# A change to a kernel

A Trainium2 kernel in raw Bass for eight cores. Each change is traced through the code before it is run; then its result is given, and at the end why.

## The inputs

From the reference program:

~~~python
kernel_name = 'mk_seq_postln_d1_jaxref_2048_0b6d9c'
~~~

The reference program's inputs, by name, type and shape, before any split over the cores:

~~~text
L0_attn_x: float32 [4, 2048, 2048]
L0_attn_w_q: float32 [2048, 2048]
L0_attn_w_k: float32 [2048, 2048]
L0_attn_w_v: float32 [2048, 2048]
L0_attn_w_o: float32 [2048, 2048]
L0_attn_gate: float32 [1]
L0_attn_memories: float32 [4, 2048, 2048]
L0_attn_memory_norms: float32 [4, 2048]
L0_ffn_w_up: float32 [4096, 2048]
L0_ffn_w_down: float32 [2048, 4096]
~~~

## The kernel

This version passes the check below. Parts that the changes do not touch are left out, as marked.

~~~python
import math
import numpy as np
import ml_dtypes
from contextlib import ExitStack
import concourse.bass as bass
import concourse.mybir as mybir
from concourse.bass_utils import run_bass_kernel_spmd
F32 = mybir.dt.float32
BF16 = mybir.dt.bfloat16
F8 = mybir.dt.float8e4
ALU = mybir.AluOpType
AX = mybir.AxisListType
AF = mybir.ActivationFunctionType
BF = ml_dtypes.bfloat16
D = 2048
S = 2048
M4 = 4
DI = 4096
NCK = 16
NCI = 32
OWN = 1024
CH = 512
ATT_SCALE = float(128) ** -0.5
# ... lines 24 to 26 left out
Q_EPS = 1e-5
NB8 = 8
QUNITS = ([(oc, 0) for oc in range(4)] + [(oc, 1) for oc in range(4)]
          + [(oc, lc) for oc in range(4, NCK) for lc in (0, 1)]
          + [(oc, lc) for oc in range(NCK) for lc in (2, 3)])
# ... lines 32 to 40 stand in the diff
        return [("m", 0, ss) for ss in FIRST_MEM.get(step, [])]
# ... lines 42 to 56 stand in the diff
    xB = dt("xB", [4 * 128, NCK * CH], F32, kind="ExternalInput")
    x_own = dt("x_own", [OWN, D], F32, kind="ExternalInput")
# ... lines 59 to 64 left out
    wupB = dt("wupB", [8 * 128, NCK * CH], F32, kind="ExternalInput")
    wdnB = dt("wdnB", [4 * 128, NCI * CH], F32, kind="ExternalInput")
# ... lines 67 to 73 left out
    wup8 = dt("wup8", [8 * 128, NCK * CH], F8, kind="Internal")
    wdn8 = dt("wdn8", [4 * 128, NCI * CH], F8, kind="Internal")
    x2d = dt("x2d", [OWN, D], F32, kind="Internal")
    sigd = dt("sigd", [NCK * 128, OWN], BF16, kind="Internal")
    root = ExitStack()
    with root:
        def sem(name):
            return root.enter_context(nc.semaphore(name))
        base = (int(nc.sbuf_base) + 31) // 32 * 32
        def tile(name, parts, cols, dtype, at):
            return nc.alloc_sbuf_tensor_at(name, [parts, cols], dtype, offset=base + at)
        idb = tile("idb", 128, 128, BF16, 212544)
        onerf = tile("onerf", 1, 128, F32, 212000)
        onecf = tile("onecf", 128, 1, F32, 211968)
        gb = tile("gb", 128, 2, F32, 211680)
# ... lines 89 to 91 left out
        swpart = tile("swpart", 128, 128, F32, 210816)
        swr = tile("swr", 1, 8, F32, 210464)
        mntf = tile("mntf", 128, NCK * M4, F32, 210176)
        mntb = tile("mntb", 128, NCK * M4, BF16, 210048)
        xTb = tile("xTb", 128, NCK * S, BF16, 0)
        wq = [tile("wq%d" % i, 128, NCK * 128, BF16, (131072 if i < 8 else 32768) + 4096 * i) for i in range(NCK)]
        qT = tile("qT", 128, NCK * OWN, BF16, 98304)
# ... lines 99 to 101 left out
        sig = [tile("sig%d" % i, 128, CH, BF16, 184320 + 1024 * i) for i in range(3)]
        maskb = tile("maskb", 128, 256, BF16, 187392)
        nmax = tile("nmax", 128, 4, F32, 187904)
        den = tile("den", 128, 4, F32, 187936)
        rden = tile("rden", 128, 4, F32, 187968)
# ... lines 107 to 109 left out
        swst = [tile("swst%d" % i, 128, 1024, F32, 188416 + 4096 * i) for i in range(4)]
        rawT = tile("rawT", 4, OWN, F32, 204800)
        kw = tile("kw", 128, NCK * 256, BF16, 131072)
# ... lines 113 to 129 stand in the diff
        xq = tile("xq", 128, D, BF16, 204800)
        xqT = tile("xqT", 128, 8 * D, BF16, 65536)
        wup = [tile("wup%d" % j, 128, NCK * CH, F8, 131072 + 8192 * j if j < 6 else 98304 + 8192 * (j - 6))
               for j in range(8)]
        wdn = [tile("wdn%d" % u, 128, NCI * CH, F8, at) for u, at in enumerate((65536, 81920, 114688, 98304))]
# ... lines 135 to 137 left out
        rq = [tile("rq0", 128, 1024, BF16, 204800), tile("rq1", 128, 1024, BF16, 206848)]
        rqT = [tile("rqT%d" % ss, 128, DI, BF16, 8192 * ss) for ss in range(8)]
# ... lines 140 to 146 stand in the diff
        pm = tile("pm", 128, 16, F32, 209376)
        c8 = [tile("c8_%d" % i, 128, 8, F32, 209440 + 32 * i) for i in range(17)]
        (ve1, sd1, rs1, nb1, mx1, qs1, f1, rm2, hm2, ih2, s2c, hh2, f2, ve2, sd2, rs2, nb2) = c8
        ps_all = root.enter_context(nc.psum_tensor("ps_all", [128, 4096], F32))
        ps = [ps_all[:, i * 512:(i + 1) * 512] for i in range(8)]
        psb_all = ps_all.bitcast(BF16)
        psb = [psb_all[:, i * 1024:(i + 1) * 1024] for i in range(8)]
        v_own, s_own = sem("v_own"), sem("s_own")
        owned = {"v": 0, "s": 0}
        def vset(ins):
            owned["v"] += 1
            ins.then_inc(v_own, 1)
            nc.vector.wait_ge(v_own, owned["v"])
# ... lines 160 to 166 left out
        wq_in = [sem("wq_in%d" % i) for i in range(NCK)]
        k_in, v_in, sig_in = sem("k_in"), sem("v_in"), sem("sig_in")
        sw_in = [sem("sw_in%d" % i) for i in range(4)]
        mem_in = [sem("mem_in%d" % i) for i in range(4)]
# ... lines 171 to 185 stand in the diff
        wo_in = [sem("wo_in%d" % i) for i in range(4)]
        wu_in = [sem("wu_in%d" % i) for i in range(8)]
        wd_in = [sem("wd_in%d" % i) for i in range(4)]
        x2_in = [sem("x2_in%d" % i) for i in range(4)]
        xr_in, x2_st = [sem("xr_in0"), sem("xr_in1")], [sem("x2_st0"), sem("x2_st1")]
        out_st = [sem("out_st%d" % i) for i in range(4)]
        cell_mm, cell_ev = sem("cell_mm"), sem("cell_ev")
        l1a_v, l1_s, l1b_v, x2_s, l1c_v, mag_s, xq_v = (
            sem(n) for n in ("l1a_v", "l1_s", "l1b_v", "x2_s", "l1c_v", "mag_s", "xq_v"))
        xt_in, rt_in = sem("xt_in"), [sem("rt_in0"), sem("rt_in1")]
        s2_v, sq_s, rq_v = (sem(n) for n in ("s2_v", "sq_s", "rq_v"))
        l2a_v, l2_s, l2b_v, ob_s = (sem(n) for n in ("l2a_v", "l2_s", "l2b_v", "ob_s"))
        WO, UP, DN = 0, 32, 96
# ... lines 199 to 236 stand in the diff
                    g.dma_start(xTb[:, lc * 8192 + dq * 2048: lc * 8192 + (dq + 1) * 2048],
                                xB.ap()[lc * 128:(lc + 1) * 128, dq * 2048:(dq + 1) * 2048]
                                ).then_inc(x_in[lc] if lc else x0_in[dq], 16)
# ... lines 240 to 266 left out
                                ).then_inc(mem_in[mem_slot(k)], 16)
            def sigma(dcs):
# ... lines 269 to 278 stand in the diff
            sigma(range(8, 12))
            g.wait_ge(ac_mm, CELL["o", 55, 0] + 1)
            sigma(range(12, 16))
            g.wait_ge(ac_mm, CELL["v", 7, 15] + 1)
# ... lines 283 to 289 left out
            for ht in range(4):
                g.wait_ge(m_mm, (8 * 12, 8 * 13, 8 * 14, 8 * 14)[ht])
                if ht == 3:
                    g.wait_ge(m_ev, 24)
                for dq in range(4):
# ... lines 295 to 307 stand in the diff
                g.wait_ge(x2_s, b + 1)
                g.dma_start(x2d.ap()[b * 128:(b + 1) * 128, :], yb[b % 2][:]).then_inc(x2_st[b % 2], 16)
            for b in range(6):
# ... lines 311 to 313 left out
                g.dma_start(yb[b % 2][:], x_own.ap()[(b + 2) * 128:(b + 3) * 128, :]).then_inc(xr_in[b % 2], 16)
            keep(6)
            g.wait_ge(cell_mm, UP)
# ... lines 317 to 331 stand in the diff
                if ss >= 4:
                    g.wait_ge(out_st[ss % 4], 16)
                g.dma_start(yd[ss % 4][:], x2d.ap()[ss * 128:(ss + 1) * 128, :]).then_inc(x2_in[ss % 4], 16)
        def sync_program(sy):
            for dst, given in ((idb, identb), (onerf, onesrf), (onecf, onescf), (id4, ident4),
# ... lines 337 to 385 stand in the diff
            for i in range(4):
                sy.wait_ge(out_st[i], 32)
        def tensor_program(t):
            def raw(n):
# ... lines 390 to 397 stand in the diff
                    t.wait_ge(q_ev, n - 3)
                if lc:
                    t.wait_ge(x_in[lc], 64)
                for dc in range(NCK):
                    if n == 0 and dc % 4 == 0:
                        t.wait_ge(x0_in[dc // 4], 16)
                    mm = t.matmul(ps[n % 4][:, 0:CH], wq[oc][:, dc * 128:(dc + 1) * 128],
# ... lines 405 to 417 stand in the diff
                dst = free_cell(("k", p, n))
                for dc in range(NCK):
                    mm = t.matmul(dst[:, 0:CH], kw[:, dc * 256 + hip * 128: dc * 256 + hip * 128 + 128],
# ... lines 421 to 423 left out
            def values(p, kb):
                t.wait_ge(v_in, 16 * (p + 1))
                dst = free_cell(("v", p, kb))
                c0 = (kb // 4) * 8192 + (kb % 4) * 128
                for dc in range(NCK):
                    mm = t.matmul(dst[:, 0:256], xTb[:, c0 + dc * CH: c0 + dc * CH + 128],
                                  vw[:, dc * 256:(dc + 1) * 256], start=(dc == 0), stop=(dc == NCK - 1))
                mm.then_inc(ac_mm, 1)
# ... lines 432 to 438 stand in the diff
                    for oc in range(NCK):
                        mm = t.matmul(ps[0][0:1, 0:M4], sbarF[:, oc:oc + 1], mntf[:, oc * M4:(oc + 1) * M4],
                                      start=(oc == 0), stop=(oc == NCK - 1))
                    mm.then_inc(rel_mm, 1)
# ... lines 443 to 452 left out
            def retrieve(k, ss, dst):
                for dc in range(NCK):
                    mm = t.matmul(dst[:, 0:CH], sigT[:, dc * OWN + ss * 128: dc * OWN + (ss + 1) * 128],
                                  memt[mem_slot(k)][:, dc * CH:(dc + 1) * CH],
                                  start=(dc == 0), stop=(dc == NCK - 1))
                return mm
            def scored(step):
                p, h, j = step // 16, step // 8, step % 8
# ... lines 461 to 507 stand in the diff
                    if kind == "k":
# ... lines 509 to 511 left out
                    else:
# ... lines 513 to 531 stand in the diff
                t.wait_ge(m_ev, 32 * (oc // 4 + 1) - 8)
                if oc >= 2:
                    t.wait_ge(t_ev, oc - 1)
                for ss in range(8):
                    c0 = ss * CH + (oc % 4) * 128
# ... lines 537 to 568 left out
            for ss in range(8):
                for ht in range(4):
# ... lines 571 to 573 left out
                    if ss == 0:
                        t.wait_ge(m_ev, 120)
# ... lines 576 to 581 stand in the diff
                    c = UP + 8 * ss + j
                    dst = cell_bank(c)
# ... lines 584 to 603 left out
        def scalar_program(s):
            s.wait_ge(const_in, 112)
            s.activation(rr[0:1, 15:16], gb[0:1, 0:1], AF.Sigmoid).then_inc(g_sig, 1)
            for n in range(NQ):
                s.wait_ge(q_mm, n + 1)
                if n >= 2:
                    s.wait_ge(q_ev, n - 1)
                s.activation(qneg[n % 2][:], ps[n % 4][:, 0:CH], AF.Relu, scale=-1.0).then_inc(q_relu, 1)
                s.wait_ge(q_relu, n + 1)
                s.activation(qexp[n % 2][:], qneg[n % 2][:], AF.Exp, scale=-1.0).then_inc(q_exp, 1)
# ... lines 614 to 620 stand in the diff
                elif kind == "m":
                    s.wait_ge(ac_mm, i + 1)
                    s.activation(acc[0][:, n * CH:(n + 1) * CH], bank[:, 0:CH], AF.Copy,
                                 scale=coefb[:, n * M4:n * M4 + 1]).then_inc(ac_ev, 1)
                    return
                elif kind == "v":
                    dst, given = vv[p % 2][:, n * 256:(n + 1) * 256], bank[:, 0:256]
                elif kind == "o":
# ... lines 629 to 647 stand in the diff
            for n in range(8):
                taken(("k", 0, n))
# ... lines 650 to 661 stand in the diff
                    taken(cells.pop(0))
# ... lines 663 to 676 stand in the diff
                s.activation(sd1[:, b:b + 1], ve1[:, b:b + 1], AF.Sqrt).then_inc(l1_s, 1)
# ... lines 678 to 697 left out
        def vector_program(v):
# ... lines 699 to 725 stand in the diff
            vset(v.tensor_reduce(sbarF[:], sbar[:].rearrange("p (c l) -> p c l", l=4), AX.X, ALU.add))
# ... lines 727 to 732 left out
            vset(v.reduce_max(rr[0:1, 4:5], rr[0:1, 0:M4], AX.X))
            v.tensor_single_scalar(rr[0:1, 5:9], rr[0:1, 0:M4], rr[0:1, 4:5], ALU.subtract).then_inc(rel_v, 1)
            v.wait_ge(rel_exp, 1)
# ... lines 736 to 741 stand in the diff
            vset(v.tensor_single_scalar(coefb[:], ps[3][:, 0:8 * M4], ATT_EPS, ALU.max))
            vset(v.reciprocal(coefb[:], coefb[:]))
# ... lines 744 to 750 left out
            def divided(step):
                c = step % 4
# ... lines 753 to 801 stand in the diff
                cols = slice(oc * OWN, (oc + 1) * OWN)
                v.wait_ge(t_mm, oc + 1)
                v.scalar_tensor_tensor(lsT[:, cols], psb[6 + oc % 2][:, 0:1024], gb[:, 0:1], lsT[:, cols],
                                       ALU.mult, ALU.add).then_inc(t_ev, 1)
            v.wait_ge(ac_ev, len(CELL))
            for i in range(120):
# ... lines 808 to 818 left out
                else:
                    if et:
                        v.wait_ge(t_mm, 4 * et)
                    v.scalar_tensor_tensor(mtok[:, ss * CH:(ss + 1) * CH], ps[i % 6][:, 0:CH], coef, sums,
                                           ALU.mult, ALU.add).then_inc(m_ev, 1)
                if k >= 4 and m == 0 and ss >= 2 and ss % 2 == 0:
# ... lines 825 to 833 stand in the diff
                c = WO + 4 * ss + ht
                y = yb[ss % 2][:, ht * CH:(ht + 1) * CH]
                if ht == 0:
# ... lines 837 to 871 left out
            for ss in range(8):
                for ht in range(4):
# ... lines 874 to 879 stand in the diff
                if j == 0 and ss >= 1:
                    v.wait_ge(sq_s, 4 * ss - 4)
                    v.wait_ge(x2_st[0], 64)
# ... lines 883 to 904 left out
            for ss in range(8):
                for j in range(8):
                    up_cell(ss, j)
                    if ss == 0 and j < 4:
# ... lines 909 to 914 stand in the diff
                y = yd[ss % 4][:, u * CH:(u + 1) * CH]
# ... lines 916 to 950 left out
    other = np.full((128, 128), -1e9 if h == 0 else 0.0)
    return np.concatenate([tri, other], axis=1).astype(BF)
# ... lines 953 to 963 left out
def _blocked(w, width):
    rows, cols = w.shape
    b = w.reshape(rows // 128, 128, cols // width, width).transpose(2, 1, 0, 3)
    return np.ascontiguousarray(b.reshape(cols // width * 128, rows // 128 * width))
def kernel(**inputs):
# ... lines 969 to 971 left out
    shared = {
        "wqB": _blocked(f32("L0_attn_w_q").T, 128),
        "wkB": _blocked(f32("L0_attn_w_k").T, 256),
        "wvB": _blocked(f32("L0_attn_w_v").T, 256),
        "woB": _blocked(f32("L0_attn_w_o").T, CH),
        "wupB": _blocked(f32("L0_ffn_w_up").T, CH),
# ... lines 978 to 986 left out
    for core in range(8):
        h = core % 2
# ... lines 989 to 995 stand in the diff
    outp = np.empty((4, S, D), np.float32)
    for core in range(8):
        outp[core // 2, own_rows(core % 2)] = np.asarray(res.results[core]["out"])
    return outp
~~~

## The check

Each version is built for the chip and then run in the instruction-level simulator with its race detector on. The run must end, and the outputs must be finite and agree with the reference within bounds. A version can fail by a data race, a semaphore race, a deadlock, NaN or inf, wrong values, a read of memory that it has not written, or a refusal by the build. The simulator fills memory that was never written with NaN and refuses most reads of bytes that still belong to an earlier tile. The race detector takes semaphore waits and drains, with what follows from them, as order. Queue order serves between TensorE's matmuls and transposes, except in the row-tile case below; on another engine it does not order a compute instruction's write after an earlier compute instruction's read, whatever the distance. It also counts as data races, when nothing orders them, two engines on one PSUM bank and 32-partition quadrant, reads included; two matmuls from different row tiles of one tiling mode into one bank and quadrant; and two Pool instructions in which different Q7 cores both read or both write the same 16 partitions, the cores being counted from each operand's start partition. A wait on an engine's compute instruction covers its earlier compute instructions. Most reads of SBUF or PSUM bytes last written under another tensor's name are refused, padding included.

## Change 1, to the kernel above

~~~diff
--- before.py
+++ after.py
@@ -32,9 +32,12 @@
 NQ = len(QUNITS)
 NPAIR = 8
 NSTEP = 16 * NPAIR
-MAG_Q, MAG_KV = 48, 14
-SUM_STEP, THR_STEP, PIECE_STEP, LAST_PAIR = 45, 47, 50, 112
-FIRST_MEM = {123: [0], 124: [1], 125: [2], 126: [3], 127: [4], 128: [5], 129: [6, 7]}
+MAG_Q, MAG_KV = 57, 5
+SUM_STEP, THR_STEP, PIECE_STEP = 5, 7, 10
+S_BANKS = ((0, 1), (1, 1), (2, 2), (4, 2), (0, 3), (3, 3), (0, 4), (2, 4))
+LAG = 4
+LAST_PAIR = 112
+FIRST_MEM = {123: [0], 124: [1], 125: [2], 126: [3], 127: [4], 128: [5], 129: [6], 130: [7]}
 def beside(step):
     p, t = divmod(step, 16)
     if step >= NSTEP or (t >= 8 and p == NPAIR - 1):
@@ -42,15 +45,23 @@
     return [("v", p, t), ("v", p, 8 + t)] if t < 8 else [("k", p + 1, t - 8)]
 def cell_order():
     cells = [("k", 0, n) for n in range(8)]
-    for step in range(NSTEP + 2):
+    for step in range(NSTEP + LAG):
         cells += beside(step)
-        if step % 2 and step >= 3:
-            cells.append(("o", (step - 3) // 2, 0))
+        if step % 2 and step > LAG:
+            cells.append(("o", (step - LAG - 1) // 2, 0))
         if step in (SUM_STEP, THR_STEP):
             cells.append(("w", step, 0))
     return {c: i for i, c in enumerate(cells)}
 CELL = cell_order()
-NA, NP = 30, 64
+NA, NM, NP = 48, 64, 128
+def pieces_a(step):
+    return max(0, min(NA, (step - PIECE_STEP + 1) * NA // 98))
+def pieces_m(i):
+    return NA + max(0, min(NM - NA, (i - 2) // 3))
+def mags_m(i):
+    return 64 + max(0, min(64, (i - 5) * 64 // 104))
+def pieces_u(c):
+    return NM + max(0, min(NP - NM, (c - 1) * 64 // 59))
 def build_program():
     nc = bass.Bass("TRN2", target_bir_lowering=False)
     dt = nc.dram_tensor
@@ -113,17 +124,21 @@
         vw = tile("vw", 128, NCK * 256, BF16, 139264)
         kT = [tile("kT0", 128, 2 * S, BF16, 147456), tile("kT1", 128, 2 * S, BF16, 65536)]
         vv = [tile("vv0", 128, 16 * 256, BF16, 155648), tile("vv1", 128, 16 * 256, BF16, 73728)]
-        pt = [tile("pt0", 128, 16 * 256, BF16, 81920), tile("pt1", 128, 16 * 256, BF16, 90112)]
-        pp = [tile("pp%d" % i, 128, S, BF16, 163840 + 4096 * i) for i in range(3)]
+        pt = [tile("pt%d" % i, 128, 16 * 256, BF16, at) for i, at in enumerate((81920, 90112, 176128))]
+        pp = [tile("pp%d" % i, 128, S, BF16, at) for i, at in enumerate((163840, 167936, 172032, 204800))]
         sigT = tile("sigT", 128, NCK * OWN, BF16, 131072)
         ring = (0, 16384, 32768, 188416)
         memt = [tile("mem%d" % i, 128, NCK * CH, BF16, at) for i, at in enumerate(ring)]
         acc = [tile("acc0", 128, 8 * CH, F32, 49152), tile("acc1", 128, 8 * CH, F32, 81920)]
         mtok = tile("mtok", 128, 8 * CH, BF16, 65536)
-        wstA = [tile("wstA0", 128, 2048, F32, 188416), tile("wstA1", 128, 2048, F32, 196608)]
-        wstM = [tile("wstM0", 128, 2048, F32, 163840), tile("wstM1", 128, 2048, F32, 73728)]
-        tnb = tile("tnb", 128, 2048, BF16, 176128)
-        tout = [tile("tout0", 128, 2048, F8, 180224), tile("tout1", 128, 2048, F8, 182272)]
+        staging = []
+        for at in (188416, 163840, 114688):
+            late = 8192 if at == 163840 else 12288
+            staging.append(([tile("wst0_%d" % at, 128, 1024, F32, at), tile("wst1_%d" % at, 128, 1024, F32, at + 4096)],
+                            tile("tnb_%d" % at, 128, 1024, BF16, at + late),
+                            [tile("tout0_%d" % at, 128, 1024, F8, at + late + 2048),
+                             tile("tout1_%d" % at, 128, 1024, F8, at + late + 3072)]))
+        swdn = [tile("swdn%d" % i, 128, 1024, F32, at) for i, at in enumerate((73728, 77824, 176128, 180224))]
         wos = [tile("wos%d" % i, 128, NCK * CH, BF16, 16384 * i) for i in range(4)]
         yb = [tile("yb0", 128, D, F32, 180224), tile("yb1", 128, D, F32, 188416)]
         mag = tile("mag", 128, D, F32, 196608)
@@ -140,7 +155,7 @@
         yd = [tile("yd%d" % i, 128, D, F32, 131072 + 8192 * i) for i in range(4)]
         magc = tile("magc", 128, 1, F32, 208896)
         sw4 = tile("sw4", 128, 4, F32, 208928)
-        swupb, swdnb, thrup, thrdn = (sw4[:, i:i + 1] for i in range(4))
+        swupb, thrup, swdnb, thrdn = (sw4[:, i:i + 1] for i in range(4))
         st1 = tile("st1", 128, 48, F32, 209056)
         mv1 = tile("mv1", 128, 16, F32, 209248)
         mv2 = tile("mv2", 128, 16, F32, 209312)
@@ -171,15 +186,15 @@
         q_mm, q_cp, q_ev, q_relu, q_exp, raw_mm, raw_v = (
             sem(n) for n in ("q_mm", "q_cp", "q_ev", "q_relu", "q_exp", "raw_mm", "raw_v"))
         sig_st = [sem("sig_st%d" % i) for i in range(3)]
-        s_mm, mx_v, p_s, n_v, tb_mm, pt_ev = (
-            sem(n) for n in ("s_mm", "mx_v", "p_s", "n_v", "tb_mm", "pt_ev"))
+        s_mm, mx_v, p_s, n_v = (sem(n) for n in ("s_mm", "mx_v", "p_s", "n_v"))
+        pt_in = [sem("pt_in%d" % i) for i in range(4)]
         ac_mm, ac_ev = sem("ac_mm"), sem("ac_ev")
         g_sig, g_mm, g_v, sw_red = (sem(n) for n in ("g_sig", "g_mm", "g_v", "sw_red"))
         sg_all = sem("sg_all")
         rel_mm, rel_v, rel_exp, wt_v, wt_mm = (sem(n) for n in ("rel_mm", "rel_v", "rel_exp", "wt_v", "wt_mm"))
         rawt_mm, coef_v = sem("rawt_mm"), sem("coef_v")
         m_mm, m_ev = sem("m_mm"), sem("m_ev")
-        swred_v, swsc_v = sem("swred_v"), sem("swsc_v")
+        swred_v, swsc_v, sw_mm = sem("swred_v"), sem("swsc_v"), sem("sw_mm")
         t_mm, t_ev = sem("t_mm"), sem("t_ev")
         wt_in, wt_st = [sem("wt_in0"), sem("wt_in1")], [sem("wt_st0"), sem("wt_st1")]
         th_v = sem("th_v")
@@ -199,38 +214,29 @@
         def bank_of(c):
             return 2 + c % 6
         def piece(i):
-            if i < 32:
-                j, c = divmod(i, 4)
-                return wup8, wupB, j, c * 2048
-            u, c = divmod(i - 32, 8)
-            return wdn8, wdnB, u, c * 2048
-        def pieces_m(i):
-            return NA + max(0, min(NP - NA, (NP - NA) * (i - 4) // 96))
+            if i < 64:
+                j, c = divmod(i, 8)
+                return wup8, wupB, j, c * 1024
+            u, c = divmod(i - 64, 16)
+            return wdn8, wdnB, u, c * 1024
+        def stage_of(i):
+            return staging[0 if i < NA else 1 if i < NM else 2]
         def mem_slot(k):
             return k % 4 if k else 3
         def mem_full(k):
             return 16 * 4 * len([i for i in range(k + 1) if mem_slot(i) == mem_slot(k)])
-        areas, last_in, before = [], {0: -1, 1: -1}, []
+        last_in, score_pieces = [-1] * 6, []
         for step in range(NSTEP):
-            j = step % 8
-            area = (0, 1) if j >= 4 else (step % 2,)
-            areas.append(area)
-            before.append(max(last_in[a] for a in area))
-            for a in area:
-                last_in[a] = step
+            first, number = S_BANKS[step % 8]
+            banks = range(first, first + number)
+            score_pieces.append(sorted(((b, last_in[b]) for b in banks), key=lambda it: it[1]))
+            for b in banks:
+                last_in[b] = step
         def scores(step):
-            n = 128 * (step % 8 + 1)
-            if len(areas[step]) == 2:
-                return ps_all[:, 0:2048].rearrange("p (w c) -> p w c", w=2)[:, :, 0:n]
-            a = areas[step][0] * 1024
-            return ps_all[:, a:a + 1024].rearrange("p (w c) -> p w c", w=2)[:, :, 0:n]
-        pieces_of, piece_end = [], []
-        for step in range(NSTEP):
-            blocks = 2 * (step % 8 + 1)
-            first = piece_end[-1] if piece_end else 0
-            todo = [(s0, min(s0 + 8, blocks)) for s0 in range(0, blocks, 8)]
-            pieces_of.append([(first + i, s0, s1) for i, (s0, s1) in enumerate(todo)])
-            piece_end.append(first + len(todo))
+            a = S_BANKS[step % 8][0] * CH
+            return ps_all[:, a:a + 256 * (step % 8 + 1)]
+        def own_half(cols):
+            return cols.rearrange("p (b w c) -> p b w c", w=2, c=128)[:, :, 0, :]
         def pool_program(g):
             def chunk(lc):
                 for dq in range(4):
@@ -269,10 +275,11 @@
                 for dc in dcs:
                     g.dma_start(sigT[:, dc * OWN:(dc + 1) * OWN], sigd.ap()[dc * 128:(dc + 1) * 128, :]
                                 ).then_inc(sig_in, 16)
-            g.wait_ge(th_v, NA)
+            g.wait_ge(wt_st[0], 16 * (NA // 2))
+            g.wait_ge(wt_st[1], 16 * (NA // 2))
             memory(0)
             for i in range(3):
-                g.wait_ge(sig_st[i], 16 * len(range(i, 32, 3)))
+                g.wait_ge(sig_st[i], 16 * len(range(i, NQ, 3)))
             g.wait_ge(ac_mm, CELL["k", 7, 7] + 1)
             sigma(range(0, 4))
             g.wait_ge(s_mm, LAST_PAIR)
@@ -295,13 +302,13 @@
                     g.dma_start(wos[ht][:, dq * 2048:(dq + 1) * 2048],
                                 woB.ap()[ht * 128:(ht + 1) * 128, dq * 2048:(dq + 1) * 2048]
                                 ).then_inc(wo_in[ht], 16)
-            g.wait_ge(th_v, NP)
-            g.wait_ge(wt_st[0], 16 * (NP // 2))
-            g.wait_ge(wt_st[1], 16 * (NP // 2))
+            g.wait_ge(sw_red, 128)
             for b in range(2):
                 if b:
                     g.wait_ge(m_mm, 120)
                 g.dma_start(yb[b][:], x_own.ap()[b * 128:(b + 1) * 128, :]).then_inc(xr_in[b], 16)
+            g.wait_ge(wt_st[0], 16 * (NM // 2))
+            g.wait_ge(wt_st[1], 16 * (NM // 2))
             for j in range(6):
                 g.dma_start(wup[j][:], wup8.ap()[j * 128:(j + 1) * 128, :]).then_inc(wu_in[j], 16)
             def keep(b):
@@ -317,15 +324,21 @@
             for j in (6, 7):
                 g.dma_start(wup[j][:], wup8.ap()[j * 128:(j + 1) * 128, :]).then_inc(wu_in[j], 16)
             keep(7)
+            def made(n):
+                g.wait_ge(wt_st[0], 16 * (n // 2))
+                g.wait_ge(wt_st[1], 16 * (n // 2))
             g.wait_ge(cell_mm, UP + 32)
+            made(NM + 16)
             g.dma_start(wdn[0][:], wdn8.ap()[0:128, :]).then_inc(wd_in[0], 16)
+            g.wait_ge(cell_mm, UP + 48)
+            made(NM + 24)
+            g.dma_start(wdn[1][:, 0:8192], wdn8.ap()[128:256, 0:8192]).then_inc(wd_in[1], 16)
+            made(NP)
             g.dma_start(wdn[2][:], wdn8.ap()[256:384, :]).then_inc(wd_in[2], 16)
-            g.wait_ge(cell_mm, UP + 48)
-            g.dma_start(wdn[1][:, 0:8192], wdn8.ap()[128:256, 0:8192]).then_inc(wd_in[1], 16)
+            g.wait_ge(x2_st[0], 64)
+            g.wait_ge(x2_st[1], 64)
             g.wait_ge(cell_mm, DN)
             g.dma_start(wdn[1][:, 8192:16384], wdn8.ap()[128:256, 8192:16384]).then_inc(wd_in[1], 16)
-            g.wait_ge(x2_st[0], 64)
-            g.wait_ge(x2_st[1], 64)
             g.dma_start(yd[0][:], x2d.ap()[0:128, :]).then_inc(x2_in[0], 16)
             g.dma_start(wdn[3][:], wdn8.ap()[384:512, :]).then_inc(wd_in[3], 16)
             for ss in range(1, 8):
@@ -337,49 +350,102 @@
                                (maskb, maskc), (mntf, mnB)):
                 sy.dma_start(dst[:], given.ap()).then_inc(const_in, 16)
             sy.dma_start(gb[0:1, 0:1], gate.ap()).then_inc(const_in, 16)
-            for n in range(32):
-                oc, lc = QUNITS[n]
-                sy.wait_ge(q_ev, n + 1)
-                sy.dma_start(sigd.ap()[oc * 128:(oc + 1) * 128, lc * CH:(lc + 1) * CH], sig[n % 3][:]
-                             ).then_inc(sig_st[n % 3], 16)
-            for i in range(128):
+            def fetch_magnitude(i):
                 buf = i % 4
+                if i < 64:
+                    rb, chb = divmod(i, 8)
+                    part, dst = wupB.ap()[rb * 128:(rb + 1) * 128, chb * 1024:(chb + 1) * 1024], swst[buf]
+                else:
+                    rb, chb = divmod(i - 64, 16)
+                    part, dst = wdnB.ap()[rb * 128:(rb + 1) * 128, chb * 1024:(chb + 1) * 1024], swdn[buf]
                 if i >= 4:
                     sy.wait_ge(sw_red, i - 3)
-                if i < 64:
-                    rb, chb = divmod(i, 8)
-                    part = wupB.ap()[rb * 128:(rb + 1) * 128, chb * 1024:(chb + 1) * 1024]
-                else:
-                    rb, chb = divmod(i - 64, 16)
-                    part = wdnB.ap()[rb * 128:(rb + 1) * 128, chb * 1024:(chb + 1) * 1024]
-                sy.dma_start(swst[buf][:], part).then_inc(sw_in[buf], 16)
-            sy.wait_ge(sw_red, 128)
+                sy.dma_start(dst[:], part).then_inc(sw_in[buf], 16)
+            fetched = 0
+            for n, (oc, lc) in enumerate(QUNITS):
+                sy.wait_ge(q_ev, n + 1)
+                sy.dma_start(sigd.ap()[oc * 128:(oc + 1) * 128, lc * 256:(lc + 1) * 256], own_half(sig[n % 3][:])
+                             ).then_inc(sig_st[n % 3], 16)
+                if n >= 20:
+                    while fetched < min(64, 4 + sum(1 + i % 2 for i in range(NQ - 38, n))):
+                        fetch_magnitude(fetched)
+                        fetched += 1
+            while fetched < 64:
+                fetch_magnitude(fetched)
+                fetched += 1
             def fetch(i):
                 kept, given, row, col = piece(i)
-                wst = wstA if i < NA else wstM
-                sy.dma_start(wst[i % 2][:], given.ap()[row * 128:(row + 1) * 128, col:col + 2048]
+                sy.dma_start(stage_of(i)[0][i % 2][:], given.ap()[row * 128:(row + 1) * 128, col:col + 1024]
                              ).then_inc(wt_in[i % 2], 16)
-            fetch(0)
-            fetch(1)
-            for i in range(NP):
+            def store(i):
                 kept, given, row, col = piece(i)
-                if i + 2 == NA:
-                    sy.wait_ge(n_v, NSTEP)
-                    sy.wait_ge(ac_mm, len(CELL))
                 sy.wait_ge(th_v, i + 1)
-                sy.dma_start(kept.ap()[row * 128:(row + 1) * 128, col:col + 2048], tout[i % 2][:]
+                sy.dma_start(kept.ap()[row * 128:(row + 1) * 128, col:col + 1024], stage_of(i)[2][i % 2][:]
                              ).then_inc(wt_st[i % 2], 16)
-                if i + 2 < NP:
-                    fetch(i + 2)
-            for ss in range(8):
+            def turn(step):
+                i, half = divmod(step, 2)
+                blocks = 2 * (step % 8 + 1)
+                sy.wait_ge(n_v, step + 1)
+                if i >= 3:
+                    sy.wait_ge(ac_mm, CELL["o", i - 3, 0] + 1)
+                dst = pt[i % 3][:, 0:blocks * 256].rearrange("p (c w) -> p c w", w=256)
+                sy.dma_start(dst[:, :, half * 128:(half + 1) * 128], pp[step % 4][:, 0:blocks * 128], transpose=True
+                             ).then_inc(pt_in[step % 4], 16)
+            stored = 0
+            for step in range(NSTEP + 1):
+                if step:
+                    turn(step - 1)
+                if step == THR_STEP:
+                    sy.wait_ge(sw_red, 64)
+                    fetch(0)
+                    fetch(1)
+                while stored < pieces_a(step):
+                    store(stored)
+                    if stored + 2 < NA:
+                        fetch(stored + 2)
+                    stored += 1
+            sy.wait_ge(ac_mm, len(CELL))
+            fetch(NA)
+            fetch(NA + 1)
+            for i in range(4):
+                fetch_magnitude(64 + i)
+            fetched = 68
+            for i in range(120):
+                while stored < pieces_m(i):
+                    store(stored)
+                    if stored + 2 < NM:
+                        fetch(stored + 2)
+                    stored += 1
+                while fetched < min(128, mags_m(i) + 4):
+                    fetch_magnitude(fetched)
+                    fetched += 1
+            def turn_x(ss):
                 sy.wait_ge(xq_v, ss + 1)
                 sy.dma_start(xqT[:, ss * D:(ss + 1) * D].rearrange("p (c w) -> p c w", w=128), xq[:], transpose=True
                              ).then_inc(xt_in, 16)
-            for n in range(32):
+            def turn_r(n):
                 ss, k = divmod(n, 4)
                 sy.wait_ge(rq_v, n + 1)
                 sy.dma_start(rqT[ss][:, k * 1024:(k + 1) * 1024].rearrange("p (c w) -> p c w", w=128), rq[n % 2][:],
                              transpose=True).then_inc(rt_in[n % 2], 16)
+            for ss in range(7):
+                turn_x(ss)
+            sy.wait_ge(cell_mm, UP)
+            fetch(NM)
+            fetch(NM + 1)
+            for c in range(64):
+                ss, j = divmod(c, 8)
+                if ss == 0 and j == 3:
+                    turn_x(7)
+                if ss and 1 <= j <= 4:
+                    turn_r(4 * (ss - 1) + j - 1)
+                while stored < pieces_u(c):
+                    store(stored)
+                    if stored + 2 < NP:
+                        fetch(stored + 2)
+                    stored += 1
+            for k in range(4):
+                turn_r(28 + k)
             for ss in range(8):
                 sy.wait_ge(ob_s, ss + 1)
                 sy.dma_start(out.ap()[ss * 128:(ss + 1) * 128, :], yd[ss % 4][:]).then_inc(out_st[ss % 4], 16)
@@ -390,8 +456,8 @@
                 oc, lc = QUNITS[n]
                 t.wait_ge(mn_in, 16)
                 t.wait_ge(q_ev, n + 1)
-                t.matmul(ps[6 + lc][0:M4, 0:CH], mntb[:, oc * M4:(oc + 1) * M4], sig[n % 3][:],
-                         start=(oc == 0), stop=(oc == NCK - 1)).then_inc(raw_mm, 1)
+                t.matmul(ps[4 + lc % 2][0:M4, (lc // 2) * 256:(lc // 2 + 1) * 256], mntb[:, oc * M4:(oc + 1) * M4],
+                         own_half(sig[n % 3][:]), start=(oc == 0), stop=(oc == NCK - 1)).then_inc(raw_mm, 1)
             for n, (oc, lc) in enumerate(QUNITS):
                 t.wait_ge(wq_in[oc], 16)
                 if n >= 4:
@@ -405,13 +471,13 @@
                                   xTb[:, lc * 8192 + dc * CH: lc * 8192 + (dc + 1) * CH],
                                   start=(dc == 0), stop=(dc == NCK - 1))
                 mm.then_inc(q_mm, 1)
-                if 2 <= n < 34:
+                if n >= 2:
                     raw(n - 2)
             def free_cell(cell):
                 i = CELL[cell]
                 if i >= 2:
                     t.wait_ge(ac_ev, i - 1)
-                return ps[4 + i % 2]
+                return ps[6 + i % 2]
             def keys(p, n):
                 hip, st = divmod(n, 4)
                 t.wait_ge(k_in, 16 * (p + 1))
@@ -432,7 +498,8 @@
             for n in range(8):
                 keys(0, n)
                 if n == 1:
-                    t.wait_ge(q_ev, NQ)
+                    raw(NQ - 2)
+                    raw(NQ - 1)
                     t.wait_ge(g_sig, 1)
                     t.matmul(ps[2][:, 0:1], onerf[:, :], rr[0:1, 15:16], start=True, stop=True).then_inc(g_mm, 1)
                     t.wait_ge(sg_all, 1)
@@ -461,47 +528,35 @@
                 n = 128 * (j + 1)
                 if step % 16 == 0:
                     t.wait_ge(ac_ev, CELL["k", p, 7] + 1)
-                if before[step] >= 0:
-                    t.wait_ge(p_s, before[step] + 1)
-                dst = scores(step)
+                first = S_BANKS[j][0]
                 k0 = (h % 2) * S
                 qq = qT[:, h * OWN + j * 128: h * OWN + (j + 1) * 128]
-                for w in range(2):
-                    for c0 in range(0, n, CH):
-                        c1 = min(n, c0 + CH)
-                        t.matmul(dst[:, w, c0:c1], qq, kT[p % 2][:, k0 + w * OWN + c0: k0 + w * OWN + c1],
-                                 start=True, stop=(c1 < n))
-                for w in range(2):
-                    mm = t.matmul(dst[:, w, n - 128:n], idb[:], maskb[:, w * 128:(w + 1) * 128],
-                                  start=False, stop=True)
+                for b, last in score_pieces[step]:
+                    c0 = (b - first) * CH
+                    c1 = min(c0 + CH, 2 * n)
+                    if last >= 0:
+                        t.wait_ge(p_s, last + 1)
+                    mm = t.matmul(ps[b][:, 0:c1 - c0], qq, kT[p % 2][:, k0 + c0: k0 + c1],
+                                  start=True, stop=(c1 < 2 * n))
+                    if c1 == 2 * n:
+                        mm = t.matmul(ps[b][:, c1 - c0 - 256:c1 - c0], idb[:], maskb[:], start=False, stop=True)
                 mm.then_inc(s_mm, 1)
-            def weights_turned(step):
-                n = 128 * (step % 8 + 1)
-                t.wait_ge(n_v, step + 1)
-                for b, s0, s1 in pieces_of[step]:
-                    if b >= 2:
-                        t.wait_ge(pt_ev, b - 1)
-                    for s_ in range(s0, s1):
-                        c0 = (s_ % 2) * n + (s_ // 2) * 128
-                        mm = t.transpose(psb[6 + b % 2][:, (s_ - s0) * 128:(s_ - s0 + 1) * 128],
-                                         pp[step % 3][:, c0:c0 + 128], idb[:])
-                    mm.then_inc(tb_mm, 1)
             def outputs(i):
                 h, two = divmod(i, 4)
                 p = h // 2
                 step = 2 * i + 1
-                t.wait_ge(pt_ev, piece_end[step])
+                for st in (step - 1, step):
+                    t.wait_ge(pt_in[st % 4], 16 * (st // 4 + 1))
                 t.wait_ge(ac_ev, CELL["v", p, 8 + 2 * two + 1] + 1)
                 dst = free_cell(("o", i, 0))
                 blocks = 4 * two + 4
                 for s_ in range(blocks):
-                    kb = (s_ % 2) * 8 + s_ // 2
                     c0 = 0 if s_ < blocks - 2 else 128
-                    mm = t.matmul(dst[:, c0:256], vv[p % 2][:, kb * 256 + (h % 2) * 128: kb * 256 + (h % 2) * 128 + 128],
+                    mm = t.matmul(dst[:, c0:256], vv[p % 2][:, s_ * 256 + (h % 2) * 128: s_ * 256 + (h % 2) * 128 + 128],
                                   pt[i % 2][:, s_ * 256 + c0:(s_ + 1) * 256],
                                   start=(s_ == 0), stop=(s_ == blocks - 1))
                 mm.then_inc(ac_mm, 1)
-            for step in range(NSTEP + 2):
+            for step in range(NSTEP + LAG):
                 if step < NSTEP:
                     scored(step)
                 for kind, p_, n in beside(step):
@@ -513,19 +568,16 @@
                         t.wait_ge(sig_in, 256)
                         t.wait_ge(mem_in[mem_slot(0)], mem_full(0))
                         retrieve(0, n, free_cell(("m", 0, n))).then_inc(ac_mm, 1)
-                if 1 <= step <= NSTEP:
-                    weights_turned(step - 1)
-                if step % 2 and step >= 3:
-                    outputs((step - 3) // 2)
+                if step % 2 and step > LAG:
+                    outputs((step - LAG - 1) // 2)
                 if step == SUM_STEP:
                     t.wait_ge(swred_v, 1)
                     dst = free_cell(("w", step, 0))
-                    t.matmul(dst[0:1, 0:1], pm[:, 0:1], onecf[:, 0:1], start=True, stop=True)
-                    t.matmul(dst[0:1, 1:2], pm[:, 1:2], onecf[:, 0:1], start=True, stop=True).then_inc(ac_mm, 1)
+                    t.matmul(dst[0:1, 0:1], pm[:, 0:1], onecf[:, 0:1], start=True, stop=True).then_inc(ac_mm, 1)
                 if step == THR_STEP:
                     t.wait_ge(swsc_v, 1)
                     dst = free_cell(("w", step, 0))
-                    t.matmul(dst[:, 0:4], onerf[:, :], swr[0:1, 2:6], start=True, stop=True).then_inc(ac_mm, 1)
+                    t.matmul(dst[:, 0:2], onerf[:, :], swr[0:1, 2:4], start=True, stop=True).then_inc(ac_mm, 1)
             t.wait_ge(p_s, NSTEP)
             t.wait_ge(ac_ev, len(CELL))
             def turned(oc):
@@ -576,6 +628,12 @@
                         t.wait_ge(wo_in[ht], 64)
                     cell_bank(c)
                     projected(ss, ht, range(NCK)).then_inc(cell_mm, 1)
+                    if c == 4:
+                        t.wait_ge(swred_v, 2)
+                        t.matmul(ps[0][0:1, 0:1], pm[:, 1:2], onecf[:, 0:1], start=True, stop=True).then_inc(sw_mm, 1)
+                    if c == 8:
+                        t.wait_ge(swsc_v, 2)
+                        t.matmul(ps[0][:, 0:2], onerf[:, :], swr[0:1, 6:8], start=True, stop=True).then_inc(sw_mm, 1)
             for ss in range(8):
                 t.wait_ge(xt_in, 16 * (ss + 1))
                 for j in range(8):
@@ -614,7 +672,7 @@
             def taken(cell):
                 kind, p, n = cell
                 i = CELL[cell]
-                bank = ps[4 + i % 2]
+                bank = ps[6 + i % 2]
                 if kind == "k":
                     hip, st = divmod(n, 4)
                     dst, given = kT[p % 2][:, hip * S + st * CH: hip * S + (st + 1) * CH], bank[:, 0:CH]
@@ -629,19 +687,9 @@
                     h, two = divmod(p, 4)
                     dst, given = lsT[:, h * OWN + two * 256: h * OWN + (two + 1) * 256], bank[:, 0:256]
                 if kind == "w":
-                    dst, given = (swr[0:1, 0:2], bank[0:1, 0:2]) if p == SUM_STEP else (sw4[:, 0:4], bank[:, 0:4])
+                    dst, given = (swr[0:1, 0:1], bank[0:1, 0:1]) if p == SUM_STEP else (sw4[:, 0:2], bank[:, 0:2])
                 s.wait_ge(ac_mm, i + 1)
                 s.activation(dst, given, AF.Copy).then_inc(ac_ev, 1)
-            def weights_taken(step):
-                i, half = divmod(step, 2)
-                for b, s0, s1 in pieces_of[step]:
-                    s.wait_ge(tb_mm, b + 1)
-                    if i >= 2:
-                        s.wait_ge(ac_mm, CELL["o", i - 2, 0] + 1)
-                    dst = pt[i % 2][:, s0 * 256:s1 * 256].rearrange("p (c w) -> p c w", w=256)
-                    s.activation(dst[:, :, half * 128:(half + 1) * 128],
-                                 psb[6 + b % 2][:, 0:(s1 - s0) * 128].rearrange("p (c w) -> p c w", w=128), AF.Copy
-                                 ).then_inc(pt_ev, 1)
             def rel_weights():
                 s.wait_ge(rel_v, 1)
                 s.activation(rr[0:1, 9:13], rr[0:1, 5:9], AF.Exp).then_inc(rel_exp, 1)
@@ -650,12 +698,10 @@
                 if n == 1:
                     rel_weights()
             s.wait_ge(coef_v, 8)
-            for step in range(NSTEP + 3):
+            for step in range(NSTEP + LAG + 1):
                 cells = beside(step)
-                if 2 <= step <= NSTEP + 1:
-                    weights_taken(step - 2)
-                if step % 2 == 0 and step >= 4:
-                    taken(("o", (step - 4) // 2, 0))
+                if step % 2 == 0 and step > LAG + 1:
+                    taken(("o", (step - LAG - 2) // 2, 0))
                 if step - 1 in (SUM_STEP, THR_STEP):
                     taken(("w", step - 1, 0))
                 if len(cells) == 2 and step < NSTEP:
@@ -663,14 +709,13 @@
                 if step < NSTEP:
                     n = 128 * (step % 8 + 1)
                     s.wait_ge(mx_v, step + 1)
-                    if step >= 3:
-                        s.wait_ge(tb_mm, piece_end[step - 3])
-                    s.activation(pp[step % 3][:, 0:2 * n].rearrange("p (w c) -> p w c", w=2), scores(step), AF.Exp,
+                    if step >= 4:
+                        s.wait_ge(pt_in[step % 4], 16 * (step // 4))
+                    s.activation(pp[step % 4][:, 0:2 * n], scores(step), AF.Exp,
                                  bias=nmax[:, step % 4:step % 4 + 1], accum_out=den[:, step % 4:step % 4 + 1]
                                  ).then_inc(p_s, 1)
                 for cell in cells:
                     taken(cell)
-            s.wait_ge(th_v, NP)
             for b in range(8):
                 y = yb[b % 2][:]
                 s.wait_ge(l1a_v, b + 1)
@@ -699,27 +744,22 @@
             def magnitude(i):
                 buf = i % 4
                 v.wait_ge(sw_in[buf], 16 * (i // 4 + 1))
-                v.reduce_sum(swpart[:, i:i + 1], swst[buf][:], AX.X, apply_absolute_value=True
+                v.reduce_sum(swpart[:, i:i + 1], (swst if i < 64 else swdn)[buf][:], AX.X, apply_absolute_value=True
                              ).then_inc(sw_red, 1)
             mags = 0
             for n, (oc, lc) in enumerate(QUNITS):
-                if lc < 2:
-                    v.wait_ge(q_relu, n + 1)
-                    v.tensor_single_scalar(qT[:, oc * OWN + lc * CH: oc * OWN + (lc + 1) * CH],
-                                           ps[n % 4][:, 0:CH], ATT_SCALE, ALU.mult).then_inc(q_cp, 1)
+                v.wait_ge(q_relu, n + 1)
+                v.tensor_single_scalar(
+                    qT[:, oc * OWN + lc * 256: oc * OWN + (lc + 1) * 256].rearrange("p (b c) -> p b c", c=128),
+                    own_half(ps[n % 4][:, 0:CH]), ATT_SCALE, ALU.mult).then_inc(q_cp, 1)
                 v.wait_ge(q_exp, n + 1)
                 if n >= 3:
                     v.wait_ge(q_ev, n - 2)
-                    v.wait_ge(raw_mm, min(32, n - 2))
-                    v.wait_ge(sig_st[n % 3], 16 * len(range(n % 3, min(n, 32), 3)))
+                    v.wait_ge(raw_mm, n - 2)
+                    v.wait_ge(sig_st[n % 3], 16 * (n // 3))
                 v.scalar_tensor_tensor(sig[n % 3][:], ps[n % 4][:, 0:CH], 0.0, qexp[n % 2][:], ALU.max, ALU.add,
                                        accum_out=sbar[:, oc * 4 + lc: oc * 4 + lc + 1]).then_inc(q_ev, 1)
-                if n == 34:
-                    v.wait_ge(raw_mm, 32)
-                    for lc_ in range(2):
-                        v.tensor_copy(rawT[0:M4, lc_ * CH:(lc_ + 1) * CH], ps[6 + lc_][0:M4, 0:CH]
-                                      ).then_inc(raw_v, 1)
-                for _ in range(1 + n % 2 if n >= NQ - 32 else 0):
+                for _ in range(1 + n % 2 if n >= NQ - 38 else 0):
                     magnitude(mags)
                     mags += 1
             v.wait_ge(q_ev, NQ)
@@ -736,6 +776,10 @@
             vset(v.reduce_sum(rr[0:1, 13:14], rr[0:1, 9:13], AX.X))
             vset(v.reciprocal(rr[0:1, 14:15], rr[0:1, 13:14]))
             v.tensor_single_scalar(rr[0:1, 9:13], rr[0:1, 9:13], rr[0:1, 14:15], ALU.mult).then_inc(wt_v, 1)
+            v.wait_ge(raw_mm, NQ)
+            for half in range(2):
+                v.tensor_copy(rawT[0:M4, :].rearrange("p (k h c) -> p h k c", k=2, h=2)[:, half],
+                              ps[4 + half][0:M4, 0:CH].rearrange("p (k c) -> p k c", k=2)).then_inc(raw_v, 1)
             v.wait_ge(wt_mm, 1)
             vset(v.tensor_copy(wtilb[:], ps[1][:, 0:M4]))
             v.wait_ge(rawt_mm, 1)
@@ -753,49 +797,45 @@
                 n = 128 * (step % 8 + 1)
                 v.wait_ge(p_s, step + 1)
                 vset(v.reciprocal(rden[:, c:c + 1], den[:, c:c + 1]))
-                v.tensor_scalar(pp[step % 3][:, 0:2 * n], pp[step % 3][:, 0:2 * n], rden[:, c:c + 1], gb[:, 1:2],
+                v.tensor_scalar(pp[step % 4][:, 0:2 * n], pp[step % 4][:, 0:2 * n], rden[:, c:c + 1], gb[:, 1:2],
                                 ALU.mult, ALU.mult).then_inc(n_v, 1)
-            def mean_parts():
-                v.wait_ge(sw_red, 128)
-                vset(v.reduce_sum(pm[:, 0:1], swpart[:, 0:64], AX.X))
-                v.reduce_sum(pm[:, 1:2], swpart[:, 64:128], AX.X).then_inc(swred_v, 1)
-            def thresholds():
-                v.wait_ge(ac_ev, CELL["w", SUM_STEP, 0] + 1)
-                vset(v.tensor_scalar(swr[0:1, 2:4], swr[0:1, 0:2], 1.0 / (D * DI), Q_EPS, ALU.mult, ALU.max))
-                v.tensor_single_scalar(swr[0:1, 4:6], swr[0:1, 2:4], 0.5, ALU.mult).then_inc(swsc_v, 1)
-            def ternary_half(n):
-                i, second = divmod(n, 2)
-                thr = thrup if i < 32 else thrdn
-                wst = (wstA if i < NA else wstM)[i % 2]
-                if not second:
-                    v.wait_ge(wt_in[i % 2], 16 * (i // 2 + 1))
-                    if i:
-                        v.wait_ge(th_v, i)
-                    vset(v.tensor_scalar(tnb[:], wst[:], -1.0, thr, ALU.mult, ALU.is_gt))
-                else:
-                    if i >= 2:
-                        v.wait_ge(wt_st[i % 2], 16 * (i // 2))
-                    v.scalar_tensor_tensor(tout[i % 2][:], wst[:], thr, tnb[:],
-                                           ALU.is_gt, ALU.subtract, saturate=False).then_inc(th_v, 1)
-            halves = 0
+            def mean_parts(k):
+                v.wait_ge(sw_red, 64 * (k + 1))
+                v.reduce_sum(pm[:, k:k + 1], swpart[:, 64 * k:64 * (k + 1)], AX.X).then_inc(swred_v, 1)
+            def threshold(total, c):
+                vset(v.tensor_scalar(swr[0:1, c:c + 1], total, 1.0 / (D * DI), Q_EPS, ALU.mult, ALU.max))
+                v.tensor_single_scalar(swr[0:1, c + 1:c + 2], swr[0:1, c:c + 1], 0.5, ALU.mult).then_inc(swsc_v, 1)
+            def ternary(i):
+                thr = thrup if i < 64 else thrdn
+                wst, tnb, tout = stage_of(i)
+                v.wait_ge(wt_in[i % 2], 16 * (i // 2 + 1))
+                if i:
+                    v.wait_ge(th_v, i)
+                vset(v.tensor_scalar(tnb[:], wst[i % 2][:], -1.0, thr, ALU.mult, ALU.is_gt))
+                if i >= 2:
+                    v.wait_ge(wt_st[i % 2], 16 * (i // 2))
+                v.scalar_tensor_tensor(tout[i % 2][:], wst[i % 2][:], thr, tnb[:],
+                                       ALU.is_gt, ALU.subtract, saturate=False).then_inc(th_v, 1)
+            pieces = 0
             for step in range(NSTEP):
                 c = step % 4
                 v.wait_ge(s_mm, step + 1)
-                v.tensor_reduce(nmax[:, c:c + 1], scores(step), AX.XY, ALU.max, negate=True).then_inc(mx_v, 1)
+                v.tensor_reduce(nmax[:, c:c + 1], scores(step), AX.X, ALU.max, negate=True).then_inc(mx_v, 1)
                 if step:
                     divided(step - 1)
-                for _ in range(min(2 if step % 8 < 4 else 1, 128 - mags)):
+                if mags < 64:
                     magnitude(mags)
                     mags += 1
                 if step == SUM_STEP - 1:
-                    mean_parts()
+                    mean_parts(0)
                 if step == SUM_STEP + 1:
-                    thresholds()
+                    v.wait_ge(ac_ev, CELL["w", SUM_STEP, 0] + 1)
+                    threshold(swr[0:1, 0:1], 2)
                 if step == PIECE_STEP - 1:
                     v.wait_ge(ac_ev, CELL["w", THR_STEP, 0] + 1)
-                if step >= PIECE_STEP and halves < 2 * NA:
-                    ternary_half(halves)
-                    halves += 1
+                while pieces < pieces_a(step):
+                    ternary(pieces)
+                    pieces += 1
             divided(NSTEP - 1)
             v.memset(magc[:], MAGIC)
             def gated(oc):
@@ -825,9 +865,13 @@
                     gated(k - 4 + ss // 2 - 1)
                 if k >= 4 and m == 1 and ss == 0:
                     gated(k - 5 + 3)
-                for piece_ in range(pieces_m(i), pieces_m(i + 1)):
-                    ternary_half(2 * piece_)
-                    ternary_half(2 * piece_ + 1)
+                while pieces < pieces_m(i):
+                    ternary(pieces)
+                    pieces += 1
+                while mags < mags_m(i):
+                    magnitude(mags)
+                    mags += 1
+            mean_parts(1)
             for oc in range(12, 16):
                 gated(oc)
             def wo_cell(ss, ht):
@@ -874,6 +918,12 @@
                     wo_cell(ss, ht)
                     if ss:
                         ln1_step(ss - 1, ht)
+                    if ss == 1 and ht == 1:
+                        v.wait_ge(sw_mm, 1)
+                        threshold(ps[0][0:1, 0:1], 6)
+                    if ss == 2 and ht == 1:
+                        v.wait_ge(sw_mm, 2)
+                        vset(v.tensor_copy(sw4[:, 2:4], ps[0][:, 0:2]))
                 ln1_moments(ss)
             def up_cell(ss, j):
                 c = UP + 8 * ss + j
@@ -909,6 +959,9 @@
                         ln1_step(7, j)
                     if ss and 1 <= j <= 4:
                         r_whole(ss - 1, j - 1)
+                    while pieces < pieces_u(8 * ss + j):
+                        ternary(pieces)
+                        pieces += 1
                 r_scale(ss)
             def down_cell(ss, u):
                 c = DN + 4 * ss + u
@@ -989,7 +1042,7 @@
         own, other = own_rows(h), own_rows(1 - h)
         xb = xall[core // 2]
         in_maps.append({
-            **shared, "xB": _blocked(xb[np.concatenate([own, other])].T, CH), "x_own": f32c(xb[own]),
+            **shared, "xB": _blocked(xb[np.stack([own.reshape(8, 128), other.reshape(8, 128)], 1).reshape(-1)].T, CH), "x_own": f32c(xb[own]),
             "gate": gaten, "maskc": _mask(h), **cst,
         })
     res = run_bass_kernel_spmd(nc, in_maps, core_ids=list(range(8)))
~~~

### Trace

1. The hunks in diff order.
 - Constants: `MAG_Q, MAG_KV`, `SUM_STEP, THR_STEP, PIECE_STEP`, the new `S_BANKS`, `LAG = 4`, `FIRST_MEM`.
 - `cell_order`: "o" cells lag by LAG; NA, NM, NP and helpers `pieces_a`, `pieces_m`, `mags_m`, `pieces_u`.
 - SBUF: three `pt`, four `pp`, `staging` in place of wstA/wstM/tnb/tout, and `swdn`; `sw4` columns are reordered.
 - Semaphores: tb_mm and pt_ev go; `pt_in` (4) and `sw_mm` come.
 - Helpers: `piece` of 1024 columns, `score_pieces`, flat `scores`, `own_half`.
 - Pool: waits on wt_st, new order of wdn loads, `made`.
 - Sync: magnitudes interleaved, `turn` (DMA transpose of weights), fetch/store schedules, turn_x/turn_r.
 - Tensor: raw to banks 4 and 5, cells to banks 6 and 7, new `scored`, `weights_turned` removed, `outputs` waits on pt_in, sw_mm matmuls.
 - Scalar: `weights_taken` removed, exp into `pp[step % 4]`.
 - Vector: q units, rawT, mean/threshold split, `ternary`.
 - Host: xB interleaves own and other blocks of 128 rows.

2. Query phase. QUNITS has 4+4+24+32 = 64 units. Raw writes `ps[4 + lc % 2][0:M4, (lc // 2) * 256:...]`. Could the start flag of lc=2 spoil lc=0 in bank 4? All lc 0 and 1 units come in the first 32, so the lc=0 group has ended at oc=15 before lc=2 starts at oc=0. The Trainium skill's PSUM page says `first_mm` clears bits and not data, so columns 0:256 keep their sums. Units 62 and 63 follow in `raw(NQ - 2)`, `raw(NQ - 1)`; the vector waits `raw_mm` at 64 before copying rawT. Closed.

3. Magnitudes. From n=26 to 63, 38 units give 19·1+19·2 = 57 = MAG_Q; one more at each of steps 0 to 6 makes 64. `mean_parts(0)` at step 4 waits sw_red 64, yet only 57+5 = 62 have been issued if the seven that MAG_KV covers are ignored. MAG_KV is now 5, and 57+5 = 62 before the step loop; its loop is in lines left out. With it, steps 0 and 1 bring 64, which agrees with SUM_STEP-1 = 4. Closed as far as printed lines go.

4. Scores. `S_BANKS` widths: j=0 needs 256 columns in bank 0; j=7 needs 2048 in banks 2 to 5. At j=4, 1280 columns take banks 0, 1, 2. Each bank's previous reader is awaited by `t.wait_ge(p_s, last + 1)`: at step 6, banks 0,1,2 were last used at step 4 and bank 3 at step 5. The exp follows the max through mx_v, so p_s covers both reads. Cells use 6 and 7, so no bank is shared. The mask lies in the last 256 columns; 256(j+1) is a multiple of 256, so it never straddles a bank. Closed.

5. Buffers of `pp`. Exp at step 4 writes pp[0] after `pt_in[0]` ≥ 16, the completion of turn(0). At step 7 it needs pt_in[3] ≥ 16, turn(3). `divided` writes pp before n_v, and turn waits n_v. pp[3] at 204800 covers rawT; the scalar waits `coef_v` 8 before its steps. Closed.

6. Buffers of `pt`, writer side: `dst = pt[i % 3][:, 0:blocks * 256]`, with i = step // 2. Turns 0 and 1 (i=0) write pt0, blocks 0..1 of half 0 and 0..3 of half 1. Turns 2 and 3 write pt1. Turns 4 and 5 (i=2) write pt2. Turns 6 and 7 (i=3) write pt0 again, 14 and 16 blocks, behind `ac_mm` ≥ CELL["o", 0, 0] + 1, the end of outputs(0).

7. `pt`, reader side: the line in `outputs` stays `pt[i % 2][:, s_ * 256 + c0:(s_ + 1) * 256]`. Is the modulus the same? i=0 reads pt0 and i=1 reads pt1, both right. i=2 reads pt[0], while its weights are in pt[2]. So the first two trips agree and the third does not.

8. What outputs(2) then meets. It is issued at tensor step 9. Its waits are pt_in[0] and pt_in[1] ≥ 32 (turns 4 and 5), a "v" cell by ac_ev, and the cell bank by ac_ev. Turn(6) completes on pt_in[2], which no wait here names. Turn(7) completes on pt_in[3], likewise.
 Could another chain order turn(6) before this read? Only exp at step 10 takes pt_in[2] ≥ 32. Before outputs(2), scored(9) uses bank 1, last used at step 6, and waits p_s ≥ 7 only; `ac_ev` for cells up to k(1,0) reaches scalar work no later than step 9. The exps of steps 8 and 9 take pt_in[0] and pt_in[1] ≥ 32. None reaches pt_in[2]'s second completion.
 Could the read be ordered before the write? Turn(6) waits n_v 7 and outputs(0), not outputs(2). So the DMA write and the matmul read of pt0 have no order in either direction.

9. Which report comes first at that place? Turn(6) needs divided(6), which the vector runs at its step 7 after scored(7). The tensor still has v(0,7), v(0,15), outputs(1), scored(8), k(1,0), scored(9) and k(1,1) before outputs(2). So turn(6) is very likely issued before the read. The first matmul, s_=0, reads block 0 columns 0:256, whose halves turns 0 and 1 have already written under the name pt0. Hence that matmul is no unwritten read; it conflicts with the write of turn(6) to block 0. Blocks 4 to 11, half 1, would be unwritten (wq bytes underneath) only if turn(7) were late, and those come at later matmuls.

10. Remaining places. DMA transposes all issue from sync, one HWDGE stream, so the transposing-stream hazard does not arise. `staging[0]` at 188416 starts after `sy.wait_ge(sw_red, 64)`, past the swst reads. `threshold(ps[0]...)` reads bank 0 after sw_mm, and the cells use banks 2 to 7. The host order makes block 2b own and 2b+1 other, which fits `own_half` and `vv` index s_. Nothing earlier than step 9 is found.

11. Ranking: the stale modulus in `outputs` makes the tensor engine read pt0 unordered against the transposing DMA of steps 6 and 7. Wrong attention values would follow too, and an unwritten read is possible if the DMA runs late. The unordered access holds on every schedule and touches the first matmul of outputs(2). The forecast is a data race in SBUF on pt0.

Verdict before the run: it fails with a data race (chance of passing: 2 in 100).

### Result

The version failed with a data race.

~~~text
RaceCondition: Single-core race (core 0)
READ(pt0_98) without proper synchronization with prior op WRITE(pt0_98) that updates pt_in2 to 32, but this READ only waited on pt_in2 >= 16. The prior op is SDMA packets on HWDGE queue of SP (qSPDynamicHW) engines 0,1,2,3,4,5,6,7,8,9,10,11,12,13,14,15 (#141 on engine 0).
Prior Instruction I-737 :  SP DmaTransposeAnt out=[dt.bfloat16@pt0_98_set:[[4096, 128], [256, 14], [1, 128]]] in=[dt.bfloat16@pp2_103_set:[[2048, 128], [1, 1792]]] tile_src_rows=16 tile_src_cols=128  update:S[pt_in2]+=16
Current Instruction I-3687 :  PE Matmult out=[dt.float32@ps_all_set+3072:[[4096, 128], [1, 256]]] in=[dt.bfloat16@pt0_98_set:[[4096, 128], [1, 256]], dt.bfloat16@vv0_96_set:[[4096, 128], [1, 128]]] start_tensor_calc=True stop_tensor_calc=False tile_size=(128, 128) tile_position=(0, 0) 
~~~

## Trying a fix

Steps 7 and 8 found it. I-737 is turn(6): 14 blocks from pp2 into pt0, taking pt_in2 to 32. I-3687 is the s_=0 matmul of outputs(2), reading pt0 through `pt[i % 2]`, although its weights are in pt2.

~~~diff
--- before.py
+++ after.py
@@ -554,5 +554,5 @@
                     c0 = 0 if s_ < blocks - 2 else 128
                     mm = t.matmul(dst[:, c0:256], vv[p % 2][:, s_ * 256 + (h % 2) * 128: s_ * 256 + (h % 2) * 128 + 128],
-                                  pt[i % 2][:, s_ * 256 + c0:(s_ + 1) * 256],
+                                  pt[i % 3][:, s_ * 256 + c0:(s_ + 1) * 256],
                                   start=(s_ == 0), stop=(s_ == blocks - 1))
                 mm.then_inc(ac_mm, 1)
~~~

The read now names the buffer that turn() fills, and the two `pt_in` waits cover exactly the turns of that head block. Reuse waits for outputs(i - 3), the last reader of the same buffer, so both directions are ordered. No count, wait or address changes. The remaining risk is a later fault in the staging, magnitude or FFN schedules that this early race hid; none was found in the printed lines. Chance of passing: 93 in 100.

The patched version passed the check.

The passed run confirms the reader's new index; the patched version was not run on a chip. The try's "No count, wait or address changes" holds for the tiles' placement only: the address that the matmul reads does change, and that is the fix. The patch cures the fault: each head block's weights are read from the buffer that `turn` filled. It gives up nothing of the change, and all three buffers stay. The printed lines show no other `pt` index to mend. That the later schedules hold no hidden fault is borne out for the simulator.

## Why change 1 failed

The deciding rule is in the code and the Trainium skill's DMA page: a completion semaphore at its full count tells that that DMA's data has landed, and says nothing of a later DMA's. Before the change, `weights_taken` wrote `pt[i % 2]` too, behind `outputs(i - 2)`, and the reader waited for `pt_ev`. The change moved only the writer to `i % 3`. A chip would be harmed (not run): whatever the timing, outputs(2) does not read its own weights in pt2, but those of turns 0 and 1 or of turns 6 and 7, or older bytes in blocks that none of these has yet written.

The trace in hindsight. The forecast was right, by the real cause. Steps 7 and 8 decided it.

Step 3 is partly false. It says "the seven that MAG_KV covers"; `MAG_KV` is 5, and 57 + 5 + 2 = 64, the last two at steps 0 and 1, so its "one more at each of steps 0 to 6" is wrong too. That step also rests on a left-out loop. Step 8's "Only exp at step 10" passes over `outputs(3)`, which also waits for `pt_in[2]` at 32 but comes after the read, so its conclusion holds.

Step 9's "very likely" order is settled for the simulator: the write was issued first. The unwritten read that it weighed did not come first; its account of late blocks omits half 0, which turn 6 fills from block 2 on. The patched version has neither that nor the wrong values, since it reads the awaited buffer. Step 10's other doubts are settled for the simulator by that pass.

To carry over. When a change adds a buffer to a rotation, check that every writer and every reader of it indexes by the same modulus, and run the first trip where old and new modulus differ (here i = 2) against the waits the reader makes.
